# A change to a kernel

A Trainium2 kernel in raw Bass for eight cores. Each change is traced through the code before it is run; then its result is given, and at the end why.

## The inputs

From the reference program:

~~~python
kernel_name = 'mk_prb_d1_jaxref_2048_062567'
def setup_inputs(seed: int = 0):
    np.random.seed(seed)
    _w = jnp.asarray
    def _L0_attn_setup():
        import jax, jax.numpy as jnp
        import numpy as np
        N_HEAD = 16
        RMS_EPS = 1.1920929e-07
        def _rotate_half(u):
            u1 = u[..., ::2]
            u2 = u[..., 1::2]
            return jnp.stack((-u2, u1), axis=-1).reshape(u.shape)
        def _rope_sin_cos(T, D):
            inv_freq = 1.0 / 10000.0 ** (jnp.arange(0, D, 2, dtype=jnp.float32) / D)
            t = jnp.arange(T, dtype=jnp.float32)
            freqs = t[:, None] * inv_freq[None, :]
            sin = jnp.repeat(jnp.sin(freqs), 2, axis=-1)
            cos = jnp.repeat(jnp.cos(freqs), 2, axis=-1)
            return (sin[None, None], cos[None, None])
        def _rms_norm(u):
            return u * jax.lax.rsqrt(jnp.mean(u * u, axis=-1, keepdims=True) + RMS_EPS)
        key = jax.random.key(seed)
        k1, k2, k3 = jax.random.split(key, 3)
        B, T, C = (2, 2048, 2048)
        x = jax.random.normal(k1, (B, T, C), dtype=jnp.float32)
        W_qkv = jax.random.normal(k2, (3 * C, C), dtype=jnp.float32) * 0.02
        W_o = jax.random.normal(k3, (C, C), dtype=jnp.float32) * 0.02
        return {'x': x, 'W_qkv': W_qkv, 'W_o': W_o}
    _L0_attn_in = _L0_attn_setup()
    def _L0_ffn_setup():
        import jax, jax.numpy as jnp
        import numpy as np
        NUM_EXPERTS = 32
        TOP_K = 4
        HIDDEN = 2048
        INTER = 768
        key = jax.random.key(seed)
        k1, k2, k3, k4 = jax.random.split(key, 4)
        hidden_states = jax.random.normal(k1, (4, 512, HIDDEN), dtype=jnp.float32)
        gate = jax.random.normal(k2, (HIDDEN, NUM_EXPERTS), dtype=jnp.float32) * 0.02
        gate_up_proj = jax.random.normal(k3, (NUM_EXPERTS, HIDDEN, 2 * INTER), dtype=jnp.float32) * 0.02
        down_proj = jax.random.normal(k4, (NUM_EXPERTS, INTER, HIDDEN), dtype=jnp.float32) * 0.02
        return {'hidden_states': hidden_states, 'gate': gate, 'gate_up_proj': gate_up_proj, 'down_proj': down_proj}
    _L0_ffn_in = _L0_ffn_setup()
    _d = {
        "L0_attn_x": _L0_attn_in["x"],
        "L0_attn_W_qkv": _L0_attn_in["W_qkv"],
        "L0_attn_W_o": _L0_attn_in["W_o"],
        "L0_ffn_gate": _L0_ffn_in["gate"],
        "L0_ffn_gate_up_proj": _L0_ffn_in["gate_up_proj"],
        "L0_ffn_down_proj": _L0_ffn_in["down_proj"],
    }
    _x0 = _d["L0_attn_x"]
    _d["L0_attn_x"] = jax.random.normal(jax.random.fold_in(jax.random.key(seed), 1), (4, 2048, 2048), dtype=_x0.dtype)
    del _x0
    return _d
~~~

## The kernel

This version passes the check below. Parts that the changes do not touch are left out, as marked.

~~~python
import numpy as np
import ml_dtypes
import concourse.bass as bass
import concourse.mybir as mybir
from concourse.bass_utils import run_bass_kernel_spmd
F32 = mybir.dt.float32
BF16 = mybir.dt.bfloat16
U32 = mybir.dt.uint32
I32 = mybir.dt.int32
AF = mybir.ActivationFunctionType
ALU = mybir.AluOpType
AX = mybir.AxisListType
P = 128
D = 2048
H = 16
HD = 128
TOWN = 1024
TSEQ = 2048
NE = 32
FI = 768
KD = D // P
KF = FI // P
NT = TOWN // P
NTS = TSEQ // P
NB = 2 * NE
NPC = 6
# ... lines 27 to 33 stand in the diff
SB_BASE = 16512
SB_TOP = 229344
def attention_steps():
    out = []
    for p in range(H // 2):
        out += [("V", p, tt) for tt in range(NTS // 2)]
        for h in (2 * p, 2 * p + 1):
            out += [("Q", h, t) for t in range(6)] + [("QP", h, 0), ("QS", h, 0)]
            out += [("S", h, c) for c in range(NSC)] + [("SF", h, 0)]
    return out
def output_steps():
    return [("W", og, tb) for og in range(4) for tb in range(NT)]
def piece_step(b, i):
    return ("GU", b, i) if i < 4 else ("DN", b, i - 4)
def expert_steps():
    out = [("TX", 0, 0)]
    for e in range(NE):
        m, x = 2 * e, 2 * e + 1
        out.append(piece_step(m, 0))
        if e > 0:
            out.append(("DN", m - 1, 1))
        out += [("TX", x, 0), piece_step(m, 1), piece_step(x, 0), piece_step(m, 2), piece_step(x, 1),
                piece_step(m, 3), piece_step(x, 2), ("HT", m, 0), piece_step(m, 4), piece_step(x, 3),
                piece_step(m, 5)]
        if e + 1 < NE:
            out.append(("TX", m + 2, 0))
# ... lines 60 to 78 stand in the diff
        for g in range(2) for i in range(4 * g + 4) for half in range(2)]
ENTS = [en for g in range(2) for en in ENTS if en[0] == g]
NEN = len(ENTS)
GEND = [max(t for t in range(NEN) if ENTS[t][0] == g) for g in range(2)]
MASKED = [en[3] for en in ENTS]
NMASK = sum(MASKED)
def bank_uses():
    m, a, f = {}, {}, {}
    nm, na, nf = 0, [0, 0, 0, 0], [0, 0, 0, 0]
    for i in range(NTS):
        for half in range(2):
            m["LN", i, half] = (nm % 4, nm // 4)
            nm += 1
    for kind, u, v in SCHED:
        keys = {"TX": [("TX", u, 0), ("TX", u, 1)], "GU": [("GU", u, v)], "HT": [("HT", u, 0)],
                "DN": [("DN", u, 2 * v), ("DN", u, 2 * v + 1)]}.get(kind, [])
# ... lines 95 to 106 left out
        elif kind == "W":
            fixed = [(("W", u, v), (u * NT + v) % 4)]
# ... lines 109 to 115 left out
MU, AU, AF_COUNT = bank_uses()
GU_ORDER = [(u, v) for kind, u, v in SCHED if kind == "GU"]
def build_nc():
    nc = bass.Bass("TRN2", target_bir_lowering=False)
    x_d = nc.dram_tensor("x_tiles", [NTS, P, D], F32, kind="ExternalInput")
    watt_d = nc.dram_tensor("watt", [64, P, 2048], F32, kind="ExternalInput")
    gate_d = nc.dram_tensor("gate", [D, 32], F32, kind="ExternalInput")
    wall_d = nc.dram_tensor("wall", [NE * NPC * P, PW], F32, kind="ExternalInput")
    rtc_d = nc.dram_tensor("rtc", [P, 64], F32, kind="ExternalInput")
    tokc_d = nc.dram_tensor("tokc", [P, 128], U32, kind="ExternalInput")
    tab0_d = nc.dram_tensor("tab0", [P * NB, 4], U32, kind="ExternalInput")
    rope_d = nc.dram_tensor("rope", [2, P, TSEQ], BF16, kind="ExternalInput")
    mask_d = nc.dram_tensor("maskm", [2, P, P], BF16, kind="ExternalInput")
    constb_d = nc.dram_tensor("constb", [4, P, P], BF16, kind="ExternalInput")
    fconst_d = nc.dram_tensor("fconst", [P, 8], F32, kind="ExternalInput")
    ao_d = nc.dram_tensor("ao_scr", [H, P, TOWN], BF16)
    xn_d = nc.dram_tensor("xn_scr", [TOWN, D], BF16)
    tab_d = nc.dram_tensor("tab_scr", [P * NB, 4], U32)
    y4_d = [nc.dram_tensor(f"y4_scr{i}", [4 * TOWN, D // 2], F32) for i in range(2)]
    out_d = nc.dram_tensor("out", [NT, P, D], F32, kind="ExternalOutput")
    def at(name, shape, dtype, off):
        esz = {BF16: 2, F32: 4, U32: 4, I32: 4}[dtype]
        nbytes = int(np.prod(shape[1:])) * esz
        assert SB_BASE + off + nbytes <= SB_TOP, (name, off, nbytes)
        return nc.alloc_sbuf_tensor_at(name, shape, dtype, offset=SB_BASE + off)
    xnT = at("xnT", [P, KD * TSEQ], BF16, 0)
    resid = at("resid", [P, NT * D], F32, 0)
    RING = 65536
    ring = [at(f"ring{i}", [P, PW], BF16, RING + i * 12288) for i in range(NR)]
    WR = RING + NR * 12288
    wring = [at(f"wring{i}", [P, 2048], BF16, WR + i * 4096) for i in range(NW)]
    AT = WR + NW * 4096
    vbuf = at("vbuf", [P, NTS * 256], BF16, AT)
    kf = at("kf", [P, TSEQ], BF16, AT + 8192)
    qf = at("qf", [P, TOWN], BF16, AT + 12288)
    q_sb = [at(f"q_sb{i}", [P, 512], BF16, AT + 14336 + i * 1024) for i in range(2)]
    qa = [at(f"qa{i}", [P, 512], F32, AT + 16384 + i * 2048) for i in range(2)]
    attnT = [at(f"attnT{i}", [P, 512], BF16, AT + 16384 + i * 1024) for i in range(4)]
    qb = at("qb", [P, 512], F32, AT + 20480)
    rbln = at("rbln", [P, 512], F32, AT + 22528)
    rstd = at("rstd", [P, 512], BF16, AT + 24576)
    rope = at("rope_sb", [P, 2 * TSEQ], BF16, AT + 25600)
    attn_out = at("attn_out", [P, H * TOWN], BF16, AT)
    C0 = AT + 33792
    atst = [at(f"atst{i}", [P, 512], BF16, C0 + i * 1024) for i in range(2)]
    M0 = C0 + 2048
    xT = [at(f"xT{i}", [P, D], BF16, M0 + i * 4096) for i in range(2)]
    yb = [at(f"yb{i}", [P, D // 2], F32, M0 + 8192 + i * 4096) for i in range(2)]
    xg = at("xg", [P, D], BF16, M0 + 16384)
    hb = [at(f"hb{i}", [P, FI], BF16, M0 + 20480 + i * 1536) for i in range(2)]
# ... lines 166 to 174 stand in the diff
    identb = at("identb", [P, P], BF16, C1)
    permb = at("permb", [P, P], BF16, C1 + 256)
    onesb2d = at("onesb2d", [P, P], BF16, C1 + 512)
    trib = at("trib", [P, P], BF16, C1 + 768)
    maskm = at("maskm_sb", [P, 2 * P], BF16, C1 + 1024)
    tabS = at("tabS", [P, 4 * NB], U32, C1 + 1536)
    widx = at("widx", [P, 6 * 33], U32, C1 + 2560)
    rtc = at("rtc_sb", [P, 64], F32, C1 + 3360)
    fconst = at("fconst_sb", [P, 8], F32, C1 + 3680)
    pay = at("pay", [P, 128], U32, C1 + 3712)
    rowi = at("rowi", [P, 32], U32, C1 + 4224)
    gateb = at("gateb", [P, KD * 32], BF16, C1 + 4352)
    RT = AT + 8192
# ... lines 188 to 214 left out
    sem = lambda n: ES.enter_context(nc.semaphore(n))
    m_full = [sem(f"m_full{i}") for i in range(4)]
    m_free = [sem(f"m_free{i}") for i in range(4)]
    a_full = [sem(f"a_full{i}") for i in range(4)]
    a_free = [sem(f"a_free{i}") for i in range(4)]
    c_const = sem("c_const")
    c_rope = sem("c_rope")
    c_id = sem("c_id")
    c_fc = sem("c_fc")
# ... lines 224 to 230 stand in the diff
    rt_ex = sem("rt_ex")
    rt_m = sem("rt_m")
    rk_pe = sem("rk_pe")
    rt_tab = sem("rt_tab")
    rt_in = sem("rt_in")
    tab_pre = sem("tab_pre")
    tab_sc = sem("tab_sc")
    tab_in = sem("tab_in")
    w_in = [sem(f"w_in{i}") for i in range(NW)]
# ... lines 240 to 250 left out
    res_in = sem("res_in")
    r_in = [sem(f"r_in{i}") for i in range(NR)]
    rx_in = [sem(f"rx_in{i}") for i in range(NR)]
    xg_in = sem("xg_in")
# ... lines 255 to 261 stand in the diff
        return xnT[:, k * TSEQ + c0: k * TSEQ + c0 + n]
    def x_half(half, i):
# ... lines 264 to 269 stand in the diff
        if kind == "W":
            return 48 + 4 * u + v
# ... lines 272 to 277 stand in the diff
        bank, n = MU[key]
        engine.wait_ge(m_free[bank], n + 1)
    def a_filled(engine, *key):
        engine.wait_ge(a_full[AU[key][0]], AF_COUNT[key])
    def a_read(engine, *key):
        bank, n = AU[key]
        engine.wait_ge(a_free[bank], n + 1)
    def pe_ln(tensor, i):
        tensor.wait_ge(ln_out, i + 1)
        for half in range(2):
            bank, n = MU["LN", i, half]
            if n:
# ... lines 290 to 296 stand in the diff
        for half in range(2):
            m_read(tensor, "LN", i, half)
    def pe_logits(tensor):
        tensor.wait_ge(gate_in, 16)
        for tb in range(NT):
            for k in range(KD):
                mm = tensor.matmul(out=PA[3][:, tb * 32:(tb + 1) * 32], lhsT=xcols(k, tb * P, P),
# ... lines 304 to 312 left out
    def pe_v(tensor, p, tt):
        bank, n = AU["V", p, tt]
        w0 = w_piece("V", p, 0)
        if tt == 0:
            for w in (w0, w0 + 1):
                tensor.wait_ge(w_in[w % NW], w_count(w))
        if n:
            tensor.wait_ge(a_free[bank], n)
        for s in range(2):
            for k in range(KD):
                mm = tensor.matmul(out=PA[bank][:, s * 256:(s + 1) * 256],
                                   lhsT=xcols(k, (2 * tt + s) * P, P),
                                   rhs=wring[(w0 + k // 8) % NW][:, (k % 8) * 256:(k % 8 + 1) * 256],
# ... lines 326 to 332 left out
        bank, n = AU["SS", h, t]
# ... lines 334 to 338 left out
    def pe_q(tensor, h, t):
# ... lines 340 to 343 left out
        w = w_piece("Q" if t < 2 else "K", h, 0)
        if t in (0, 2):
            tensor.wait_ge(w_in[w % NW], w_count(w))
        bank, n = AU["Q", h, t]
# ... lines 348 to 350 left out
        for k in range(KD):
            mm = tensor.matmul(out=PA[bank][:], lhsT=wring[w % NW][:, k * HD:(k + 1) * HD],
# ... lines 353 to 384 left out
                          start=True, stop=True, skip_group_check=True).then_inc(a_full[bank], 1)
    def pe_w(tensor, og, tb):
        if (og, tb) == (0, 0):
            tensor.wait_ge(ao_in, 16)
# ... lines 389 to 399 stand in the diff
        tensor.wait_ge(xg_in, 16 * (b + 1))
        for half in range(2):
            bank, n = MU["TX", b, half]
            tensor.wait_ge(m_free[bank], n)
            for k in range(8):
                tr = tensor.transpose(out=PMb[bank][:, k * P:(k + 1) * P],
                                      in_=xg[:, (8 * half + k) * P:(8 * half + k + 1) * P],
                                      identity=identb[:])
            tr.then_inc(m_full[bank], 1)
    def pe_piece_in(tensor, b, i):
        n = NPC * (b // 2) + i
        if b % 2:
            tensor.wait_ge(rx_in[n % NR], 16 * (n // NR + 1))
        else:
            tensor.wait_ge(r_in[n % NR], 16 * (n // NR + 1))
        return ring[n % NR]
    def pe_gu(tensor, b, i):
        buf = pe_piece_in(tensor, b, i)
        if i == 0:
            m_read(tensor, "TX", b, 0)
            m_read(tensor, "TX", b, 1)
        bank, n = MU["GU", b, i]
        tensor.wait_ge(m_free[bank], n)
        for k in range(KD):
            mm = tensor.matmul(out=PM[bank][:, 0:384], lhsT=xT[b % 2][:, k * P:(k + 1) * P],
                               rhs=buf[:, k * 384:(k + 1) * 384], start=(k == 0), stop=(k == KD - 1))
        mm.then_inc(m_full[bank], 1)
    def pe_ht(tensor, b):
        for i in range(4):
            m_read(tensor, "GU", b, i)
        bank, n = MU["HT", b, 0]
        tensor.wait_ge(m_free[bank], n)
        for j in range(KF):
            tr = tensor.transpose(out=PMb[bank][:, j * P:(j + 1) * P], in_=hb[b % 2][:, j * P:(j + 1) * P],
                                  identity=identb[:])
        tr.then_inc(m_full[bank], 1)
    def pe_dn(tensor, b, i):
        buf = pe_piece_in(tensor, b, 4 + i)
        if i == 0:
            m_read(tensor, "HT", b, 0)
        for c in range(2):
            bank, n = MU["DN", b, 2 * i + c]
            tensor.wait_ge(m_free[bank], n)
            for j in range(KF):
                mm = tensor.matmul(out=PM[bank][:], lhsT=hT[:, j * P:(j + 1) * P],
                                   rhs=buf[:, j * 1024 + c * 512: j * 1024 + (c + 1) * 512],
                                   start=(j == 0), stop=(j == KF - 1))
            mm.then_inc(m_full[bank], 1)
    def run_tensor(tensor):
        tensor.wait_ge(c_id, 16)
        for i in range(NTS):
            pe_ln(tensor, i)
            if i == 9:
# ... lines 453 to 459 stand in the diff
        pe_x_ready(tensor, NTS - 1)
        for kind, u, v in SCHED:
            if kind == "V":
# ... lines 463 to 475 left out
            elif kind == "W":
                pe_w(tensor, u, v)
            elif kind == "TX":
# ... lines 479 to 488 left out
    def act_rstd(scalar, h, t):
        bank, n = AU["SS", h, t]
        a_filled(scalar, "SS", h, t)
        scalar.activation(out=rbln[:], in_=PA[bank][:], func=AF.Ln,
                          bias=fconst[:, 1:2], scale=1.0 / HD).then_inc(a_free[bank], 1)
        if 6 * h + t >= 1:
            scalar.wait_ge(qk_out, 6 * h + t)
        if t == 0 and h >= 1:
            a_read(scalar, "AV", h - 1, 1)
        scalar.drain()
        scalar.activation(out=rstd[:], in_=rbln[:], func=AF.Exp, scale=-0.5,
                          bias=(fconst[:, 2:3] if t < 2 else fconst[:, 3:4])).then_inc(ss_rstd, 1)
    def act_q(scalar, h, t):
# ... lines 502 to 505 left out
        bank, n = AU["Q", h, t]
        a_filled(scalar, "Q", h, t)
        scalar.copy(out=q_sb[t % 2][:], in_=PA[bank][:]).then_inc(qk_ev, 1)
    def act_s(scalar, h, c):
        if 2 * c == GEND[0] + 1:
            act_sf(scalar, h, 0)
        for t in (2 * c, 2 * c + 1):
            g, kt, c0, masked = ENTS[t]
            bank, n = AU["SC", h, t]
            a_filled(scalar, "SC", h, t)
# ... lines 516 to 519 left out
    def act_sf(scalar, h, g):
        bank, n = AU["DE", h, g]
# ... lines 522 to 524 left out
        if g == 1:
            a_read(scalar, "AV", h, 0)
        scalar.drain()
        scalar.activation(out=rstd[:], in_=rbln[:], func=AF.Exp, scale=-1.0).then_inc(den_rb, 1)
    def act_gu(scalar, b, i, q):
# ... lines 530 to 535 left out
        scalar.activation(out=s[:], in_=s[:], func=AF.Ln, bias=fconst[:, 4:5])
        scalar.drain()
        scalar.activation(out=s[:], in_=s[:], func=AF.Exp, scale=-1.0).then_inc(silu_act, 1)
    def act_dn(scalar, b, i):
        bank, n = MU["DN", b, 2 * i]
        scalar.wait_ge(m_full[bank], n + 1)
        if b >= 1:
            scalar.wait_ge(y_sc[i], 16 * b)
# ... lines 544 to 556 stand in the diff
                row = lnrow[i % 4]
                scalar.wait_ge(ln_mean, i + 1)
                scalar.activation(out=row[:, 3:4], in_=row[:, 1:2], func=AF.Ln, bias=fconst[:, 0:1])
                scalar.drain()
# ... lines 561 to 582 stand in the diff
        for kind, u, v in SCHED:
            if kind == "V":
                bank, n = AU["V", u, v]
                a_filled(scalar, "V", u, v)
                scalar.copy(out=vbuf[:, v * 512:(v + 1) * 512], in_=PA[bank][:]).then_inc(a_free[bank], 1)
# ... lines 588 to 600 left out
            elif kind == "TX":
                bank, n = MU["TX", u, 1]
                scalar.wait_ge(m_full[bank], n + 1)
                scalar.copy(out=xT[u % 2][:, 8 * P:16 * P], in_=PMb[bank]).then_inc(m_free[bank], 1)
            elif kind == "GU":
                act_gu(scalar, u, v, q)
# ... lines 607 to 612 stand in the diff
        return ap.unsqueeze(2).to_broadcast(shape)
    def outer(ap, shape):
        return ap.unsqueeze(1).to_broadcast(shape)
    def route_top4(vector):
        s832 = [P, 8, 32]
        iota = rtc[:, 0:32]
        vector.wait_ge(rt_pe, 1)
        vector.wait_ge(rt_in, 32)
# ... lines 621 to 627 left out
        for j in range(4):
# ... lines 629 to 633 left out
            vector.scalar_tensor_tensor(out=v3(r_c), in0=v3(r_eq), scalar=-64.0, in1=outer(iota, s832),
                                        op0=ALU.mult, op1=ALU.add)
# ... lines 636 to 640 left out
            vector.scalar_tensor_tensor(out=r_w[:], in0=r_oh[j][:], scalar=-4.0, in1=r_w[:], op0=ALU.mult, op1=ALU.add)
        vector.drain()
        vector.tensor_tensor(out=r_eq[:], in0=r_oh[0][:], in1=r_oh[1][:], op=ALU.add)
        vector.tensor_tensor(out=r_c[:], in0=r_oh[2][:], in1=r_oh[3][:], op=ALU.add)
        vector.memset(r_mc[:, 0:32], 0.0)
        vector.drain()
        vector.tensor_tensor(out=r_m[:], in0=r_eq[:], in1=r_c[:], op=ALU.add)
        for tb in range(NT):
            vector.drain()
            add = vector.tensor_tensor(out=r_mc[:, (tb + 1) * 32:(tb + 2) * 32], in0=r_mc[:, tb * 32:(tb + 1) * 32],
                                       in1=r_m[:, tb * 32:(tb + 1) * 32], op=ALU.add)
        add.then_inc(rt_m, 1)
        vector.tensor_reduce(out=r_s[:], in_=m4, axis=AX.X, op=ALU.add)
# ... lines 654 to 656 left out
        vector.tensor_tensor(out=pay[:].bitcast(F32).rearrange("p (a j f) -> p a j f", j=4, f=4)[:, :, :, 2],
                             in0=m4, in1=inner(r_s[:], [P, 8, 4]), op=ALU.mult)
        vector.tensor_scalar(out=r_e4[:], in0=r_e4[:], scalar1=64.0, scalar2=None, op0=ALU.add)
    def route_places(vector):
# ... lines 661 to 665 left out
        for i in range(1, 8):
            vector.drain()
            vector.scalar_tensor_tensor(out=r_nb[:], in0=r_n[:], scalar=128.0 * i, in1=r_nb[:],
                                        op0=ALU.is_gt, op1=ALU.add)
        vector.drain()
        vector.tensor_scalar(out=r_fl[:, 0:32], in0=r_nb[:], scalar1=1.0, scalar2=None, op0=ALU.is_le)
        vector.tensor_scalar(out=r_fl[:, 32:64], in0=r_nb[:], scalar1=-2.0, scalar2=0.0, op0=ALU.add, op1=ALU.max)
        vector.drain()
        vector.tensor_copy(out=r_sc[0][:], in_=r_fl[:])
        for n in range(5):
            st = 1 << n
# ... lines 677 to 679 left out
            vector.tensor_copy(out=dst[:, :, 0:st], in_=src[:, :, 0:st])
            vector.tensor_tensor(out=dst[:, :, st:32], in0=src[:, :, st:32], in1=src[:, :, 0:32 - st], op=ALU.add)
# ... lines 682 to 691 left out
        vector.tensor_reduce(out=r_xe[:], in_=big, axis=AX.X, op=ALU.add)
# ... lines 693 to 695 left out
        vector.tensor_scalar(out=r_xe[:], in0=r_xe[:], scalar1=float(NPC * P), scalar2=rtc[:, 32:33],
                             op0=ALU.mult, op1=ALU.add)
        vector.drain()
        vector.tensor_scalar(out=r_f[0][:], in0=r_f[0][:], scalar1=-float(FAR), scalar2=float(FAR),
                             op0=ALU.mult, op1=ALU.add)
        vector.drain()
        vector.tensor_tensor(out=r_xe[:], in0=r_xe[:], in1=r_f[0][:], op=ALU.add)
        vector.drain()
        for i in range(NPC):
            vector.tensor_scalar(out=widx[:, i * 33:i * 33 + 32], in0=r_xe[:], scalar1=float(i * P),
                                 scalar2=None, op0=ALU.add)
            vector.tensor_scalar(out=widx[:, i * 33 + 32:i * 33 + 33], in0=rtc[:, 33:34], scalar1=float(i * P),
                                 scalar2=None, op0=ALU.add)
        vector.scalar_tensor_tensor(out=v3(r_v), in0=outer(r_lx[:], s832), scalar=2048.0,
                                    in1=PA[2][:, 0:256].rearrange("p (a b) -> p a b", b=32),
                                    op0=ALU.mult, op1=ALU.add)
        v4 = r_v4[:].rearrange("p (a j) -> p a j", j=4)
        for j in range(4):
# ... lines 714 to 716 left out
            vector.tensor_reduce(out=v4[:, :, j:j + 1], in_=v3(r_c), axis=AX.X, op=ALU.add)
# ... lines 718 to 729 left out
        vector.scalar_tensor_tensor(out=r_f[1][:], in0=r_f[2][:], scalar=-2.0, in1=r_f[1][:], op0=ALU.add, op1=ALU.add)
# ... lines 731 to 734 left out
        vector.tensor_reduce(out=r_f[1][:], in_=big, axis=AX.X, op=ALU.add)
        vector.drain()
        vector.tensor_scalar(out=r_f[1][:], in0=r_f[1][:], scalar1=2.0, scalar2=1.0, op0=ALU.mult, op1=ALU.add)
        vector.scalar_tensor_tensor(out=r_f[2][:], in0=r_e4[:], scalar=2.0, in1=r_f[2][:], op0=ALU.mult, op1=ALU.add)
# ... lines 739 to 744 left out
        vector.tensor_tensor(out=r_f[2][:], in0=r_f[1][:], in1=r_f[2][:], op=ALU.add)
        vector.tensor_copy(out=r_f[0][:], in_=r_i[3][:])
        vector.drain()
        vector.scalar_tensor_tensor(out=rowi[:], in0=r_f[0][:], scalar=float(NB), in1=r_f[2][:],
                                    op0=ALU.mult, op1=ALU.add).then_inc(rt_tab, 1)
    def dve_ln(vector, i):
        if i < NTS:
            row = lnrow[i % 4]
            vector.wait_ge(x_in[i % NX], 16 * (i // NX + 1))
            if i >= 4:
                vector.wait_ge(ln_out, i - 3)
            for c in range(4):
                vector.bn_stats(out=lnst[i % 2][:, 6 * c:6 * c + 6], in_=xstage[i % NX][:, c * 512:(c + 1) * 512])
            vector.drain()
            vector.bn_aggr(out=row[:, 0:2], in_=lnst[i % 2][:])
            vector.drain()
# ... lines 761 to 770 stand in the diff
        vector.drain()
        vector.tensor_tensor(out=qa[t % 2][:], in0=q_sb[t % 2][:], in1=rope[:, tg * 512:(tg + 1) * 512],
                             op=ALU.mult)
    def dve_rot(vector, h, t):
        tg = t if t < 2 else t - 2
        bank, n = AU["Q", h, t]
# ... lines 777 to 793 left out
    def dve_s(vector, h, c):
        for t in (2 * c, 2 * c + 1):
            g, kt, c0, masked = ENTS[t]
            if masked:
                half = kt // NT
                bank, n = AU["SC", h, t]
                vector.wait_ge(a_free[bank], n + 1)
                vector.tensor_mul(out=attnT[t % 4][:, c0:c0 + P], in0=attnT[t % 4][:, c0:c0 + P],
                                  in1=maskm[:, half * P:(half + 1) * P]).then_inc(mk_dve, 1)
    def dve_sf(vector, h, g):
        bank, n = AU["AV", h, g]
# ... lines 805 to 809 left out
    def dve_gate(vector, b, i, q):
        bank, n = MU["GU", b, i]
        vector.wait_ge(m_full[bank], n + 1)
        vector.tensor_scalar(out=gs[q % 2][:], in0=PM[bank][:, 0:192], scalar1=-80.0, scalar2=None,
                             op0=ALU.max).then_inc(gs_dve, 1)
    def dve_hidden(vector, b, i, q):
        bank, n = MU["GU", b, i]
# ... lines 817 to 820 left out
        vector.tensor_tensor(out=hb[b % 2][:, i * 192:(i + 1) * 192], in0=gs[q % 2][:],
                             in1=PM[bank][:, 192:384], op=ALU.mult).then_inc(m_free[bank], 1)
    def dve_dn(vector, b, i):
        bank, n = MU["DN", b, 2 * i + 1]
        vector.wait_ge(m_full[bank], n + 1)
        if b >= 1:
            vector.wait_ge(y_sc[i], 16 * b)
        vector.tensor_scalar(out=yb[i][:, 512:1024], in0=PM[bank][:],
                             scalar1=tabS[:, 4 * b + 2:4 * b + 3].bitcast(F32), scalar2=None,
                             op0=ALU.mult).then_inc(m_free[bank], 1)
    def dve_w(vector, og, tb):
        bank, n = AU["W", og, tb]
        a_filled(vector, "W", og, tb)
        cols = slice(tb * D + og * 512, tb * D + og * 512 + 512)
        vector.tensor_tensor(out=resid[:, cols], in0=resid[:, cols], in1=PA[bank][:],
# ... lines 836 to 858 stand in the diff
                    dve_hidden(vector, late[1], late[2], q - 1)
                elif late[0] == "QS":
                    dve_norm(vector, late[1], 5)
                else:
                    dve_sf(vector, late[1], late[2])
                late = None
# ... lines 865 to 869 left out
            elif kind == "QS":
                late = (kind, u)
            elif kind == "S":
                dve_s(vector, u, v)
                if 2 * v == GEND[0] + 1:
                    late = ("SF", u, 0)
            elif kind == "SF":
                late = ("SF", u, 1)
            elif kind == "W":
# ... lines 879 to 886 stand in the diff
                vector.tensor_copy(out=xT[u % 2][:, 0:8 * P], in_=PMb[bank]).then_inc(m_free[bank], 1)
            elif kind == "GU":
                dve_gate(vector, u, v, q)
                q += 1
                late = (kind, u, v)
            elif kind == "HT":
                bank, n = MU["HT", u, 0]
                vector.wait_ge(m_full[bank], n + 1)
                vector.tensor_copy(out=hT[:], in_=PMb[bank][:, 0:FI]).then_inc(m_free[bank], 1)
            elif kind == "DN":
                dve_dn(vector, u, v)
    bound = {}
    def load_piece(gpsimd, n):
        e, i = n // NPC, n % NPC
        if e == NE - 1 and i >= 4:
            gpsimd.indirect_dma_start(
                out=ring[n % NR][:], out_offset=None, in_=wall_d[:],
                in_offset=bass.IndirectOffsetOnAxis(ap=widx[:, i * 33 + NE:i * 33 + NE + 1], axis=0),
                bounds_check=bound[NE * NPC * P], oob_is_err=False).then_inc(r_in[n % NR], 16)
        else:
            gpsimd.dma_start(out=ring[n % NR][:],
                             in_=wall_d[n * P:(n + 1) * P, :]).then_inc(r_in[n % NR], 16)
    def load_other(gpsimd, n):
        e, i = n // NPC, n % NPC
        gpsimd.indirect_dma_start(
            out=ring[n % NR][:], out_offset=None, in_=wall_d[:],
            in_offset=bass.IndirectOffsetOnAxis(ap=widx[:, i * 33 + e:i * 33 + e + 1], axis=0),
            bounds_check=bound[NE * NPC * P], oob_is_err=False).then_inc(rx_in[n % NR], 16)
    def load_w(gpsimd, w):
        gpsimd.dma_start(out=wring[w % NW][:], in_=watt_d[w]).then_inc(w_in[w % NW], 16)
    def gather_x(gpsimd, b):
        gpsimd.indirect_dma_start(
            out=xg[:], out_offset=None, in_=xn_d[:],
            in_offset=bass.IndirectOffsetOnAxis(ap=tabS[:, 4 * b:4 * b + 1], axis=0),
            bounds_check=bound[TOWN], oob_is_err=False).then_inc(xg_in, 16)
    def scatter_y(gpsimd, b, i):
        m_read(gpsimd, "DN", b, 2 * i)
        m_read(gpsimd, "DN", b, 2 * i + 1)
        gpsimd.indirect_dma_start(
# ... lines 926 to 954 stand in the diff
            gpsimd.indirect_dma_start(
# ... lines 956 to 969 stand in the diff
            if late is not None and kind not in ("TX", "HT"):
                scatter_y(gpsimd, late[0], late[1])
                late = None
            if kind in ("V", "Q", "W"):
                ended = w_ended(kind, u, v)
# ... lines 975 to 982 stand in the diff
                    gpsimd.wait_ge(m_full[bank], n + 1)
                    gather_x(gpsimd, u + 1)
            elif kind in ("GU", "DN"):
                piece = NPC * (u // 2) + (v if kind == "GU" else 4 + v)
                bank, n = MU[("GU", u, v) if kind == "GU" else ("DN", u, 2 * v + 1)]
                gpsimd.wait_ge(m_full[bank], n + 1)
                if u % 2 == 0:
                    load_other(gpsimd, piece)
                elif piece + NR < NE * NPC:
# ... lines 992 to 1014 stand in the diff
            for g in range(2):
                a_read(sync, "AV", h, g)
                sync.dma_start(out=ao_d[h][:, g * 512:(g + 1) * 512], in_=atst[g][:]).then_inc(at_st[g], 16)
        sync.dma_start(out=resid[:].rearrange("p (tb d) -> p tb d", d=D),
                       in_=x_d[:].rearrange("tb p d -> p tb d")[:, 0:NT, :]).then_inc(res_in, 16)
        sync.wait_ge(at_st[0], 16 * H)
        sync.wait_ge(at_st[1], 16 * H)
        sync.dma_start(out=attn_out[:].rearrange("p (h t) -> p h t", t=TOWN),
# ... lines 1023 to 1045 stand in the diff
            block.tensor(run_tensor)
            block.vector(run_vector)
            block.scalar(run_scalar)
            block.gpsimd(run_gpsimd)
    return nc
def own_rows(c):
    return c // 2, [2 * b + c % 2 for b in range(NT)]
def _host_tables():
# ... lines 1054 to 1057 left out
    for par in (0, 1):
        blocks = [2 * b + par for b in range(NT)] + [2 * b + 1 - par for b in range(NT)]
# ... lines 1060 to 1069 left out
    fconst = np.tile(np.array([[LN_EPS, RMS_EPS, -0.5 * np.log(HD), 0.0, 1.0, 0.0, 0.0, 0.0]],
                              dtype=np.float32), (P, 1))
    return rope, masks, constb, fconst
# ... lines 1073 to 1076 left out
def _attention_pieces(wqkv, wo):
    wT = wqkv.T.reshape(KD, P, 3, H, HD)
    oT = wo.T.reshape(H, P, D)
# ... lines 1080 to 1085 left out
    for og in range(4):
        out += [oT[4 * i:4 * i + 4, :, og * 512:(og + 1) * 512].transpose(1, 0, 2).reshape(P, 2048)
                for i in range(4)]
    return np.ascontiguousarray(np.stack(out))
def _route_tables():
    rtc = np.zeros((P, 64), dtype=np.float32)
    rtc[:, 0:32] = np.arange(32)
    rtc[:, 32] = np.arange(P)
    rtc[:, 33] = (NE - 1) * NPC * P + np.arange(P)
    t = (np.arange(NT)[None, :, None] * P + np.arange(P)[:, None, None]) * np.ones((1, 1, 4), dtype=np.int64)
    tokc = np.zeros((P, NT, 4, 4), dtype=np.uint32)
    tokc[..., 0] = t
    tokc[..., 1] = 4 * t + np.arange(4)
    tab0 = np.zeros((P * NB, 4), dtype=np.uint32)
    tab0[:, 0:2] = FAR
    return rtc, tokc.reshape(P, 128), tab0
def make_in_maps(L0_attn_x, L0_attn_W_qkv, L0_attn_W_o, L0_ffn_gate,
# ... lines 1103 to 1108 left out
    rtc, tokc, tab0 = _route_tables()
    rope, masks, constb, fconst = _host_tables()
# ... lines 1111 to 1132 left out
~~~

## The check

Each version is built for the chip and then run in the instruction-level simulator with its race detector on. The run must end, and the outputs must be finite and agree with the reference within bounds. A version can fail by a data race, a semaphore race, a deadlock, NaN or inf, wrong values, a read of memory that it has not written, or a refusal by the build. The simulator fills memory that was never written with NaN and refuses most reads of bytes that still belong to an earlier tile.

## Change 1, to the kernel above

~~~diff
--- before.py
+++ after.py
@@ -27,7 +27,7 @@
 PW = 6144
 NR = 5
 NW = 4
-NX = 9
+NX = 7
 FAR = 1 << 20
 LN_EPS = 1e-5
 RMS_EPS = 1.1920929e-07
@@ -60,19 +60,22 @@
         out += [("HT", x, 0), piece_step(x, 4)]
     return out + [("DN", NB - 1, 1)]
 LEAD = 16
-SPARE = 8
+SPARE = 14
 def schedule():
-    att, exp = attention_steps(), expert_steps()
-    slots = [i for i, st in enumerate(exp) if st[0] != "TX"][:-SPARE]
+    att, exp, wo = attention_steps(), expert_steps(), output_steps()
+    every = [i for i, st in enumerate(exp) if st[0] != "TX"]
+    slots, ends = every[:-SPARE], every[-NT:]
     out, pos = list(att[:LEAD]), LEAD
     for i, st in enumerate(exp):
         out.append(st)
-        if st[0] != "TX" and i <= slots[-1]:
+        if i in slots:
             upto = LEAD + -(-(slots.index(i) + 1) * (len(att) - LEAD) // len(slots))
             out += att[pos:upto]
             pos = upto
+        if i in ends:
+            out.append(wo[ends.index(i)])
     assert pos == len(att)
-    return out + output_steps()
+    return out + wo[NT:]
 NSC = 12
 SCHED = schedule()
 ENTS = [(g, half * NT + i, max(0, (i - 4 * g) * P), i >= 4 * g)
@@ -166,9 +169,12 @@
     hT = at("hT", [P, FI], BF16, M0 + 23552)
     gs = [at(f"gs{i}", [P, 192], F32, M0 + 25088 + i * 768) for i in range(2)]
     sl = [at(f"sl{i}", [P, 192], F32, M0 + 26624 + i * 768) for i in range(2)]
-    y4b = [at(f"y4b{i}", [P, 2 * D], F32, RING + i * 16384 if i < 3 else M0) for i in range(4)]
-    xstage = [at(f"xstage{i}", [P, D], F32, RING + i * 8192 if i < 7 else M0 + (i - 7) * 8192) for i in range(NX)]
-    xn_tmp = [at("xn_tmp0", [P, D], BF16, M0 + 16384), at("xn_tmp1", [P, D], BF16, M0 + 20480)]
+    y4b = [at(f"y4b{i}", [P, 2 * D], F32, off) for i, off in enumerate((RING, RING + 16384, M0))]
+    wend = [at(f"wend{i}", [P, 2048], BF16, RING + 32768 + i * 4096) for i in range(7)]
+    xstage = [at(f"xstage{i}", [P, D], F32, off) for i, off in enumerate(
+        (M0, M0 + 8192, AT, AT + 25600, RING + 36864, RING + 45056, RING + 53248))]
+    xn_tmp = [at(f"xn_tmp{i}", [P, D], BF16, off) for i, off in enumerate(
+        (M0 + 16384, M0 + 20480, WR + 8192, WR + 12288))]
     lnst = [at(f"lnst{i}", [P, 24], F32, C0 + i * 96) for i in range(2)]
     lnrow = [at(f"lnrow{i}", [P, 8], F32, C0 + 256 + i * 32) for i in range(4)]
     C1 = M0 + 28160
@@ -224,7 +230,7 @@
     x_in = [sem(f"x_in{i}") for i in range(NX)]
     ln_mean = sem("ln_mean")
     ln_out = sem("ln_out")
-    xs_st = [sem("xs_st0"), sem("xs_st1")]
+    xs_st = [sem(f"xs_st{i}") for i in range(4)]
     gate_in = sem("gate_in")
     rt_pe = sem("rt_pe")
     rt_sub = sem("rt_sub")
@@ -255,7 +261,8 @@
     gs_dve = sem("gs_dve")
     silu_act = sem("silu_act")
     y_sc = [sem("y_sc0"), sem("y_sc1")]
-    y4_in = [sem(f"y4_in{i}") for i in range(4)]
+    y4_in = [sem(f"y4_in{i}") for i in range(3)]
+    we_in = [sem(f"we_in{i}") for i in range(7)]
     cmb_dve = sem("cmb_dve")
     out_st = sem("out_st")
     def xcols(k, c0, n):
@@ -264,6 +271,8 @@
         return xnT[:].rearrange("p (k t) -> p k t", t=TSEQ)[:, 8 * half:8 * half + 8, i * P:(i + 1) * P]
     def half_in(bank):
         return PMb[bank].rearrange("p (k t) -> p k t", t=P)
+    def ln_evac_act(i, half):
+        return i >= NT or (half == 1 and i % 2 == 1)
     def w_piece(kind, u, v):
         if kind == "V":
             return 6 * u + v
@@ -272,6 +281,10 @@
         return 6 * (u // 2) + 2 + 2 * (u % 2) + (kind == "K")
     def w_count(w):
         return 16 * (w // NW + 1)
+    def wo_buffer(j):
+        if j % 11 < 4:
+            return wring[j % 11], w_in[j % 11], w_count(48 + j % 11 + 4 * (j // 11))
+        return wend[j % 11 - 4], we_in[j % 11 - 4], 16 * (j // 11 + 1)
     def mask_count(h, t):
         return h * NMASK + sum(MASKED[:t + 1])
     def m_read(engine, *key):
@@ -290,7 +303,7 @@
                 tensor.wait_ge(m_free[bank], n)
             for k in range(8):
                 tr = tensor.transpose(out=PMb[bank][:, k * P:(k + 1) * P],
-                                      in_=xn_tmp[i % 2][:, (8 * half + k) * P:(8 * half + k + 1) * P],
+                                      in_=xn_tmp[i % 4][:, (8 * half + k) * P:(8 * half + k + 1) * P],
                                       identity=identb[:])
             tr.then_inc(m_full[bank], 1)
     def pe_x_ready(tensor, i):
@@ -389,11 +402,11 @@
         bank, n = AU["W", og, tb]
         tensor.wait_ge(a_free[bank], n)
         for c in range(H):
-            w = w_piece("W", og, c // 4)
+            buf, landed, count = wo_buffer(4 * og + c // 4)
             if tb == 0 and c % 4 == 0:
-                tensor.wait_ge(w_in[w % NW], w_count(w))
+                tensor.wait_ge(landed, count)
             mm = tensor.matmul(out=PA[bank][:], lhsT=attn_out[:, c * TOWN + tb * P: c * TOWN + (tb + 1) * P],
-                               rhs=wring[w % NW][:, (c % 4) * 512:(c % 4 + 1) * 512],
+                               rhs=buf[:, (c % 4) * 512:(c % 4 + 1) * 512],
                                start=(c == 0), stop=(c == H - 1))
         mm.then_inc(a_full[bank], 1)
     def pe_tx(tensor, b):
@@ -453,7 +466,7 @@
                 pe_x_ready(tensor, 6)
                 pe_x_ready(tensor, 7)
                 pe_logits(tensor)
-            if i == 12:
+            if i == 11:
                 tensor.wait_ge(c_const, 16 * 4)
                 pe_ranks(tensor)
         pe_x_ready(tensor, NTS - 2)
@@ -544,13 +557,14 @@
         scalar.activation(out=yb[i][:, 0:512], in_=PM[bank][:], func=AF.Copy,
                           scale=tabS[:, 4 * b + 2:4 * b + 3].bitcast(F32)).then_inc(m_free[bank], 1)
     def run_scalar(scalar):
-        scalar.dma_start(out=identb[:], in_=constb_d[0]).then_inc(c_id, 16)
-        scalar.dma_start(out=fconst[:], in_=fconst_d[:]).then_inc(c_fc, 16)
         scalar.dma_start(out=trib[:], in_=constb_d[3]).then_inc(c_const, 16)
         scalar.dma_start(out=onesb2d[:], in_=constb_d[2]).then_inc(c_const, 16)
         scalar.dma_start(out=permb[:], in_=constb_d[1]).then_inc(c_const, 16)
         scalar.dma_start(out=maskm[:].rearrange("p (j t) -> p j t", t=P),
                          in_=mask_d[:].rearrange("j p t -> p j t")).then_inc(c_const, 16)
+        scalar.dma_start(out=rtc[:], in_=rtc_d[:]).then_inc(rt_in, 16)
+        scalar.dma_start(out=pay[:], in_=tokc_d[:]).then_inc(rt_in, 16)
+        scalar.dma_start(out=tab_d[:], in_=tab0_d[:]).then_inc(tab_pre, 16)
         scalar.wait_ge(c_fc, 16)
         for i in range(NTS + 1):
             if i < NTS:
@@ -561,22 +575,26 @@
                 scalar.activation(out=row[:, 3:4], in_=row[:, 3:4], func=AF.Exp, scale=-0.5)
                 scalar.drain()
                 scalar.activation(out=row[:, 4:5], in_=row[:, 2:3], func=AF.Copy, scale=row[:, 3:4])
-                if i >= 2:
-                    bank, n = MU["LN", i - 2, 1]
+                if i >= 4:
+                    bank, n = MU["LN", i - 4, 1]
                     scalar.wait_ge(m_full[bank], n + 1)
-                    if i - 2 < NT:
-                        scalar.wait_ge(xs_st[i % 2], 16 * ((i - 2) // 2 + 1))
+                    if i - 4 < NT:
+                        scalar.wait_ge(xs_st[i % 4], 16 * ((i - 4) // 4 + 1))
                 scalar.drain()
-                scalar.activation(out=xn_tmp[i % 2][:], in_=xstage[i % NX][:], func=AF.Identity,
+                scalar.activation(out=xn_tmp[i % 4][:], in_=xstage[i % NX][:], func=AF.Identity,
                                   bias=row[:, 4:5], scale=row[:, 3:4]).then_inc(ln_out, 1)
+                if i < NT:
+                    scalar.wait_ge(ln_out, i + 1)
+                    scalar.dma_start(out=xn_d[i * P:(i + 1) * P, :], in_=xn_tmp[i % 4][:]).then_inc(xs_st[i % 4], 16)
                 if i == NTS - 2:
                     scalar.dma_start(out=rope[:, 0:TSEQ], in_=rope_d[0]).then_inc(c_rope, 16)
                     scalar.dma_start(out=rope[:, TSEQ:2 * TSEQ], in_=rope_d[1]).then_inc(c_rope, 16)
-            if i >= 1 and (i - 1) % 2:
-                bank, n = MU["LN", i - 1, 1]
-                scalar.wait_ge(m_full[bank], n + 1)
-                scalar.copy(out=x_half(1, i - 1), in_=half_in(bank)).then_inc(m_free[bank], 1)
-            if i == 12:
+            for half in range(2):
+                if i >= 1 and ln_evac_act(i - 1, half):
+                    bank, n = MU["LN", i - 1, half]
+                    scalar.wait_ge(m_full[bank], n + 1)
+                    scalar.copy(out=x_half(half, i - 1), in_=half_in(bank)).then_inc(m_free[bank], 1)
+            if i == 11:
                 scalar.wait_ge(rt_sub, 1)
                 scalar.activation(out=r_w[:], in_=r_w[:], func=AF.Exp).then_inc(rt_ex, 1)
         q = 0
@@ -607,6 +625,14 @@
                 q += 1
             elif kind == "DN":
                 act_dn(scalar, u, v)
+        for s in range(2 * NT):
+            half, tb = s // NT, s % NT
+            scalar.wait_ge(cmb_dve, s + 1)
+            a_read(scalar, "W", 2 * half, tb)
+            a_read(scalar, "W", 2 * half + 1, tb)
+            scalar.dma_start(out=out_d[tb][:, half * 1024:(half + 1) * 1024],
+                             in_=resid[:, tb * D + half * 1024:tb * D + (half + 1) * 1024]).then_inc(out_st, 16)
+        scalar.wait_ge(out_st, 16 * 2 * NT)
     def v3(t, n=32):
         return t[:].rearrange("p (a b) -> p a b", b=n)
     def inner(ap, shape):
@@ -761,10 +787,11 @@
             vector.tensor_scalar(out=row[:, 2:3], in0=row[:, 0:1], scalar1=-1.0, scalar2=None,
                                  op0=ALU.mult).then_inc(ln_mean, 1)
         if i >= 2:
-            for half in range(2 - (i - 2) % 2):
-                bank, n = MU["LN", i - 2, half]
-                vector.wait_ge(m_full[bank], n + 1)
-                vector.tensor_copy(out=x_half(half, i - 2), in_=half_in(bank)).then_inc(m_free[bank], 1)
+            for half in range(2):
+                if not ln_evac_act(i - 2, half):
+                    bank, n = MU["LN", i - 2, half]
+                    vector.wait_ge(m_full[bank], n + 1)
+                    vector.tensor_copy(out=x_half(half, i - 2), in_=half_in(bank)).then_inc(m_free[bank], 1)
     def dve_cos(vector, h, t):
         tg = t if t < 2 else t - 2
         vector.wait_ge(qk_ev, 6 * h + t + 1)
@@ -836,23 +863,22 @@
                              op=ALU.add).then_inc(a_free[bank], 1)
     def dve_sum(vector, s):
         half, tb = s // NT, s % NT
-        vector.wait_ge(y4_in[s % 4], 16 * (s // 4 + 1))
+        vector.wait_ge(y4_in[s % 3], 16 * (s // 3 + 1))
         cols = slice(tb * D + half * 1024, tb * D + half * 1024 + 1024)
         for j in range(4):
             vector.drain()
             add = vector.tensor_tensor(out=resid[:, cols], in0=resid[:, cols],
-                                       in1=y4b[s % 4][:, j * 1024:(j + 1) * 1024], op=ALU.add)
+                                       in1=y4b[s % 3][:, j * 1024:(j + 1) * 1024], op=ALU.add)
         add.then_inc(cmb_dve, 1)
     def run_vector(vector):
-        for i in range(13):
+        for i in range(12):
             dve_ln(vector, i)
         route_top4(vector)
-        dve_ln(vector, 13)
+        for i in range(12, NTS):
+            dve_ln(vector, i)
         route_places(vector)
-        for i in range(14, NTS + 2):
-            dve_ln(vector, i)
         vector.wait_ge(c_rope, 32)
-        q, late = 0, None
+        q, late, sums = 0, None, 0
         for kind, u, v in SCHED:
             if late is not None:
                 if late[0] == "GU":
@@ -879,8 +905,11 @@
                 if (u, v) == (0, 0):
                     vector.wait_ge(res_in, 16)
                 dve_w(vector, u, v)
-                if u % 2:
-                    dve_sum(vector, (u // 2) * NT + v)
+                if u > 0:
+                    upto = (u * NT + v + 1 - NT) * 2 // 3
+                    for s in range(sums, upto):
+                        dve_sum(vector, s)
+                    sums = upto
             elif kind == "TX":
                 bank, n = MU["TX", u, 0]
                 vector.wait_ge(m_full[bank], n + 1)
@@ -926,29 +955,29 @@
             out=y4_d[i][:], out_offset=bass.IndirectOffsetOnAxis(ap=tabS[:, 4 * b + 1:4 * b + 2], axis=0),
             in_=yb[i][:], in_offset=None,
             bounds_check=bound[4 * TOWN], oob_is_err=False).then_inc(y_sc[i], 16)
+    def load_wo(gpsimd, j):
+        buf, landed, count = wo_buffer(j)
+        gpsimd.dma_start(out=buf[:], in_=watt_d[48 + j]).then_inc(landed, 16)
     def w_ended(kind, u, v):
         if kind == "V" and v == NTS // 2 - 1:
             return [w_piece("V", u, 0), w_piece("V", u, 1)]
         if kind == "Q" and v in (1, 5):
             return [w_piece("Q" if v == 1 else "K", u, 0)]
-        if kind == "W" and v == NT - 1:
-            return [w_piece("W", u, i) for i in range(4)]
         return []
     def run_gpsimd(gpsimd):
         for rows in (TOWN, 4 * TOWN, P * NB, NE * NPC * P):
             bound[rows] = gpsimd.to_reg(rows - 1)
         gpsimd.dma_start(out=gateb[:].rearrange("p (k o) -> p k o", o=32),
                          in_=gate_d[:].rearrange("(k p) o -> p k o", p=P)).then_inc(gate_in, 16)
-        gpsimd.wait_ge(x_in[12 - NX], 16 * 2)
+        gpsimd.wait_ge(x_in[7 % NX], 16 * 2)
         load_w(gpsimd, 0)
         load_w(gpsimd, 1)
-        gpsimd.wait_ge(x_in[15 - NX], 16 * 2)
-        for n, tiles in enumerate((11, 12, 14, 15)):
-            gpsimd.wait_ge(ln_out, tiles)
+        for n in range(3):
             load_piece(gpsimd, n)
-            if n == 1:
-                load_w(gpsimd, 2)
-                load_w(gpsimd, 3)
+        gpsimd.wait_ge(ln_out, 13)
+        load_piece(gpsimd, 3)
+        gpsimd.wait_ge(ln_out, 14)
+        load_piece(gpsimd, 4)
         gpsimd.wait_ge(tab_pre, 16)
         gpsimd.wait_ge(rt_tab, 1)
         for m in range(32):
@@ -956,14 +985,14 @@
                 out=tab_d[:], out_offset=bass.IndirectOffsetOnAxis(ap=rowi[:, m:m + 1], axis=0),
                 in_=pay[:, 4 * m:4 * m + 4], in_offset=None,
                 bounds_check=bound[P * NB], oob_is_err=False).then_inc(tab_sc, 16)
-        gpsimd.wait_ge(ln_out, NTS)
-        load_piece(gpsimd, NR - 1)
+        for half in range(2):
+            bank, n = MU["LN", NTS - 1, half]
+            gpsimd.wait_ge(m_full[bank], n + 1)
+        load_w(gpsimd, 2)
+        load_w(gpsimd, 3)
         gpsimd.wait_ge(tab_in, 16)
-        gpsimd.wait_ge(xs_st[0], 16 * (NT // 2))
-        gpsimd.wait_ge(xs_st[1], 16 * (NT // 2))
-        for half in range(2):
-            bank, n = MU["LN", NTS - 2, half]
-            gpsimd.wait_ge(m_full[bank], n + 1)
+        for i in range(4):
+            gpsimd.wait_ge(xs_st[i], 16 * (NT // 4))
         gather_x(gpsimd, 0)
         late = None
         for kind, u, v in SCHED:
@@ -975,8 +1004,11 @@
                 if ended:
                     a_filled(gpsimd, kind, u, v)
                 for w in ended:
-                    if w + NW < 64:
-                        load_w(gpsimd, w + NW)
+                    load_w(gpsimd, w + NW)
+                if kind == "W" and v == NT - 1 and u < 2:
+                    a_filled(gpsimd, kind, u, v)
+                    for j in range(4 * u + 11, min(4 * u + 15, 16)):
+                        load_wo(gpsimd, j)
             elif kind == "TX":
                 bank, n = MU["TX", u, 1]
                 if u + 1 < NB:
@@ -992,23 +1024,18 @@
                     load_piece(gpsimd, piece + NR)
                 if kind == "DN":
                     late = (u, v)
+                if (kind, u, v) == ("DN", NB - 2, 1):
+                    for j in range(4, 11):
+                        load_wo(gpsimd, j)
         if late is not None:
             scatter_y(gpsimd, late[0], late[1])
-    def store_half(sync, s):
-        half, tb = s // NT, s % NT
-        sync.dma_start(out=out_d[tb][:, half * 1024:(half + 1) * 1024],
-                       in_=resid[:, tb * D + half * 1024:tb * D + (half + 1) * 1024]).then_inc(out_st, 16)
     def run_sync(sync):
-        for i in range(NX):
-            sync.dma_start(out=xstage[i][:], in_=x_d[i]).then_inc(x_in[i], 16)
-        sync.dma_start(out=tab_d[:], in_=tab0_d[:]).then_inc(tab_pre, 16)
-        sync.dma_start(out=rtc[:], in_=rtc_d[:]).then_inc(rt_in, 16)
-        sync.dma_start(out=pay[:], in_=tokc_d[:]).then_inc(rt_in, 16)
-        for i in range(NT):
-            sync.wait_ge(ln_out, i + 1)
-            if i + NX < NTS:
-                sync.dma_start(out=xstage[i][:], in_=x_d[i + NX]).then_inc(x_in[i], 16)
-            sync.dma_start(out=xn_d[i * P:(i + 1) * P, :], in_=xn_tmp[i % 2][:]).then_inc(xs_st[i % 2], 16)
+        sync.dma_start(out=fconst[:], in_=fconst_d[:]).then_inc(c_fc, 16)
+        sync.dma_start(out=identb[:], in_=constb_d[0]).then_inc(c_id, 16)
+        for i in range(NTS):
+            if i >= NX:
+                sync.wait_ge(ln_out, i - NX + 1)
+            sync.dma_start(out=xstage[i % NX][:], in_=x_d[i]).then_inc(x_in[i % NX], 16)
         sync.wait_ge(tab_sc, 16 * 32)
         sync.dma_start(out=tabS[:], in_=tab_d[:].rearrange("(p b) f -> p (b f)", p=P)).then_inc(tab_in, 16)
         for h in range(H):
@@ -1023,23 +1050,16 @@
                        in_=ao_d[:].rearrange("h p t -> p h t")).then_inc(ao_in, 16)
         bank, n = MU["DN", NB - 1, 3]
         sync.wait_ge(m_full[bank], n + 1)
+        sync.wait_ge(y_sc[0], 16 * NB)
         for s in range(2 * NT):
             half, tb = s // NT, s % NT
-            if s == 0:
-                sync.wait_ge(y_sc[0], 16 * NB)
-            if s == 3:
+            if s == 2:
                 sync.wait_ge(y_sc[1], 16 * NB)
-            if s >= 4:
-                sync.wait_ge(cmb_dve, s - 3)
-            sync.dma_start(out=y4b[s % 4][:],
+            if s >= 3:
+                sync.wait_ge(cmb_dve, s - 2)
+            sync.dma_start(out=y4b[s % 3][:],
                            in_=y4_d[half][:].rearrange("(n p j) f -> n p (j f)", p=P, j=4)[tb]
-                           ).then_inc(y4_in[s % 4], 16)
-            if s >= 4:
-                store_half(sync, s - 4)
-        for s in range(2 * NT - 4, 2 * NT):
-            sync.wait_ge(cmb_dve, s + 1)
-            store_half(sync, s)
-        sync.wait_ge(out_st, 16 * 2 * NT)
+                           ).then_inc(y4_in[s % 3], 16)
     with ES:
         with nc.Block() as block:
             block.sync(run_sync)
~~~

### Trace

1. Hunks in order.
   - NX goes from 9 to 7. SPARE goes from 8 to 14, and `W` steps of og 0 are interleaved after the last eight non-TX expert steps.
   - `y4b` drops to three buffers, `wend` (7) is new, `xstage` moves to M0/AT/ring 3-4, and `xn_tmp` becomes four (two on `wring` 2, 3).
   - Semaphores: `xs_st` x4, `y4_in` x3, new `we_in` x7.
   - `ln_evac_act` gives both halves of tiles 8-15 to ScalarE. `wo_buffer` maps 16 W pieces.
   - PE: `xn_tmp[i % 4]`, `wo_buffer`, ranks at i == 11.
   - ScalarE: constants swapped with sync, `xn_d` stores, output stores at the end.
   - VectorE: evacuation by predicate, `y4b[s % 3]`, route order, sums spread over og 1-3.
   - GpSimd: piece, W and gather order, `load_wo`. Sync: loads only.

2. Staging bytes. Offsets: RING 65536, WR 126976, AT 143360, C0 177152, M0 179200. `xstage` 4, 5, 6 cover RING+36864..61440, which is ring slots 3 and 4. They hold tiles 4/11, 5/12, 6/13. Is slot 3 overwritten early? `gpsimd.wait_ge(ln_out, 13)` means tiles 0-12 are normalised, and 14 covers tile 13 before slot 4. Slots 0-2 are no longer staging. `sync.wait_ge(ln_out, i - NX + 1)` covers each reload: tile 7 waits 1, tile 15 waits 9.

3. `xstage[3]` at AT+25600 is also `rope`. Tile 10 is its last user. The rope DMA is issued at i = 14, after `ln_mean` 15. VectorE gives that after `wait_ge(ln_out, 11)`, so tile 10's reads are done. The size of the routing scratch at `RT` is in left-out lines.

4. `xn_tmp` of four. At i = 4 ScalarE waits `xs_st[0]` for 16, at i = 11 `xs_st[3]` for 32, and `m_full` of LN i-4. Each store follows `wait_ge(ln_out, i + 1)`. `load_w` 2 and 3 overwrite `xn_tmp` 2 and 3 after `m_full` of LN 15 on both halves; PE matmuls complete in order, so tile 14 is read too. The first gather into `xg` comes after the same waits.

5. Does the new evacuation stall? ScalarE at i = 9 copies tile 8, whose banks 0/1 were freed from tile 6 by VectorE in `dve_ln(8)`. Tile 7 half 0 goes in `dve_ln(9)`. Tiles 8-15 need no `dve_ln(16)` or `(17)`. Routing: PE logits at i = 9, VectorE `route_top4` after `dve_ln(11)`, ScalarE answers `rt_sub` at i = 11 after ln 12, PE ranks at 11. No cycle appears.

6. `route_places` now runs after `dve_ln(15)`, and PE's readiness for tile 15 depends on ScalarE only. Can attention write over routing scratch? `q_sb` lies in that range, but Q needs `w_in[2]`, loaded by GpSimd after `rt_tab`, which ends `route_places`. V steps are not so gated. Whether V uses `PA[2]`, which `route_places` reads, stands in left-out bank lines; it remains open.

7. W pieces. K of head 15 is piece 47, so `load_w` reaches 51 = W pieces 0-3, count 208 each. Pieces 4-10 go to `wend` at ("DN", 62, 1). By then PE has finished GU 63,3, leaving pieces 190 and 191 in slots 0 and 1. `wend` starts at RING+32768 inside slot 2, so it is free. Pieces 11-14 reuse `wring` after W(0,7), count 224; piece 15 reuses `wend[0]` after W(1,7), count 32. All agree with `wo_buffer`.

8. Schedule. The last eight non-TX steps are GU 63,2; HT 62; DN 62,0; GU 63,3; DN 62,1; HT 63; DN 63,0; DN 63,1. Attention ends seven non-TX steps before them. W(0,0) waits `ao_in`, which sync gives from attention alone, and a `late` GU is finished before the W body. No engine waits on a later step of another.

9. `y4b`. Buffers 0 and 1 cover ring bytes 0..32768, below `wend`. Buffer 2 covers `xT` and `yb`, loaded at s = 2 after both `y_sc` totals. Reload s = 3 waits `cmb_dve` 1. ScalarE's stores wait `cmb_dve` s+1 and both W `a_free` counts of that tile, so reads of `resid` by DMA follow both kinds of add.

10. Order of adds on VectorE. `upto = (u * NT + v + 1 - NT) * 2 // 3`. First trips: W(1,0) gives 0, W(1,1) gives 1 (s = 0), W(1,2) gives 2. For half 0 the sum's tb is already past in og 1, and og 2 touches other columns. Middle: W(2,5), k = 14, gives s = 8, so half 1 begins in og 2, before og 3 has been added. Last: W(3,7), k = 24, gives 16.

11. Can a `dve_w` of og 3 follow a sum of the same tb unordered? k = 17 after W(3,0) gives s = 10 (tb 2). W(3,2) comes after s = 11, whose `vector.drain()` closes that pair. k = 18 gives s = 11 (tb 3), k = 19 gives none, and then W(3,3) adds into tb 3 with only W(3,2) between and no drain. k = 20 after W(3,3): 40 // 3 = 13, so s = 12, half 1, tb 4, columns 9216..10240. The next step is W(3,4): `cols = slice(tb * D + og * 512, ...)` = 9728..10240.

12. What separates them? The sum's fourth add writes `resid[:, 9216:10240]` with `add.then_inc(cmb_dve, 1)`. Then `dve_w` runs `a_filled(vector, "W", og, tb)` and its `tensor_tensor` reads and writes `resid[:, 9728:10240]`. There is no drain; `late` is None here, and the W branch prints none. Does `a_filled` imply the sum? PE's W(3,4) uses bank 0 and waits for W(3,0)'s `a_free`, given long before s = 12. VectorE never waits on `cmb_dve`; the next `y4_in` wait comes after this `dve_w`. The Trainium skill says, for VectorE, that the automatic pipeline flush does not make a same-engine read-after-write safe and that a semaphore is wanted; the tail of the earlier write can be read stale. `dve_sum` itself places `vector.drain()` before each dependent add.

13. In the old order the sum of tb v followed W(odd, v), and the next W had another tb, so this pair is new. k = 21 gives s = 13 (tb 5) after W(3,4). k = 22 gives none after W(3,5), so W(3,5) directly follows s = 13 with the same tb: a second adjacent case.

14. Weighing. Staging, W buffers and waits close. The V bank is undecidable from the printed lines. The unordered adds on `resid` at W(3,3), W(3,4) and W(3,5) are fixed in program order and hold on every schedule. The forecast is a data race on `resid` on VectorE, found late in the kernel, unless the hidden V bank gives an earlier race of the same kind.

Verdict before the run: it fails with a data race (chance of passing: 12 in 100).

### Result

The version failed with a data race.

~~~text
RaceCondition: Single-core race (core 0)
READ(resid_44) without proper synchronization with prior op WRITE(resid_44) which is DVE instruction #1991, but this READ is only synchronized with DVE instructions through #1990.
Prior Instruction I-20736 : DVE TensorTensor out=[dt.float32@resid_44_set+7168:[[16384, 128], [1, 1024]]] in=[dt.float32@resid_44_set+7168:[[16384, 128], [1, 1024]], dt.float32@y4b2_86_set+3072:[[4096, 128], [1, 1024]]] op=AluOpType.add  update:S[cmb_dve]++1
Current Instruction I-20740 : DVE TensorTensor out=[dt.float32@resid_44_set+7680:[[16384, 128], [1, 512]]] in=[dt.float32@resid_44_set+7680:[[16384, 128], [1, 512]], dt.float32@PA3_set:[[512, 128], [1, 512]]] op=AluOpType.add  update:S[a_free3]++1
~~~

## Trying a fix

Step 11 found it: 7168 is tb 3, half 1, the last add of s = 11 (`y4b2`, #1991); 7680 on `PA3` is W(3,3), with only W(3,2) between. `dve_w` must order its read behind earlier sums; a drain there also covers W(3,4) and W(3,5).

~~~diff
--- before.py
+++ after.py
@@ -860,4 +860,5 @@
         a_filled(vector, "W", og, tb)
         cols = slice(tb * D + og * 512, tb * D + og * 512 + 512)
+        vector.drain()
         vector.tensor_tensor(out=resid[:, cols], in0=resid[:, cols], in1=PA[bank][:],
                              op=ALU.add).then_inc(a_free[bank], 1)
~~~

Every `dve_w` add now starts after all earlier VectorE writes, as each add of `dve_sum` already does, so all three pairs close in both directions. The drain waits on no other engine and changes no count or address. The `W` steps stand at the end of the program, so most of the new staging, routing and bank order has likely been run already. What remains is the final `y4b` reloads and the output stores, whose printed waits agree. Chance of passing: 88 in 100.

The patched version passed the check.

The run confirms that the drain in `dve_w` closes the reported race and that no fault hid behind it; the patched version was not run on a chip. The patch cures the fault but runs in all 32 `W` steps, where only W(3,3), W(3,4) and W(3,5) need it. A drain only for og 3 in the `W` branch would do.

## Why change 1 failed

VectorE program order does not by itself make a read see an earlier VectorE write. The message applies that rule, and the Trainium skill's VectorE page agrees. Before the change, `if u % 2` issued each sum after both `W` adds of its half and tb, and the next `W` had another tb.

Chip harm is unclear: the page saw one intervening instruction remove stale tails, and the two adjacent pairs reach the tail after about 480 columns.

The trace in hindsight. The forecast was right. Step 11 decided it by naming s = 11, then W(3,3) "with only W(3,2) between and no drain", which is the reported pair. Steps 12 and 13 followed the later adjacent pairs, and both recount correctly.

Step 1's "Sync: loads only" is too wide, since `run_sync` still issues the `ao_d` stores; nothing turned on it. Recounted and holding: the `ln_out` thresholds 13 and 14, `w_count` 208 and 224, piece slots 190 % 5 = 0 and 191 % 5 = 1, and the `upto` values of steps 10, 11 and 13.

Step 3 (scratch size at `RT`) and step 6 (the V bank against `PA[2]`) left points open that rest on left-out lines. The trace named no second fault. The patched version passes with both places unchanged, which settles those doubts in the simulator only.

To carry over. When VectorE accumulations into one SBUF buffer are re-paced against each other, list their issue order with column ranges and check that every overlapping pair has between them a drain or a wait that implies the earlier write is complete (the `a_filled` wait here does not), including pairs with one unrelated instruction in between.
